# A change to a kernel

A Trainium2 kernel in Tile for eight cores. Each change is traced through the code before it is run; then its result is given, and at the end why.

## The reference

~~~python
import numpy as np
import jax
import jax.numpy as jnp
def _softmax(x, axis=-1):
    return jax.nn.softmax(x, axis=axis)
def _gelu(x):
    return jax.nn.gelu(x, approximate=True)
def _silu(x):
    return jax.nn.silu(x)
def _sigmoid(x):
    return jax.nn.sigmoid(x)
def _layernorm(x, axis=-1, eps=1e-05):
    m = jnp.mean(x, axis=axis, keepdims=True)
    v = jnp.var(x, axis=axis, keepdims=True)
    return (x - m) / jnp.sqrt(v + eps)
def _scatter_add(tgt, idx, src, axis=0):
    return tgt.at[idx].add(src)
def _segment_sum(src, seg, n):
    return jax.ops.segment_sum(src, seg, n)
kernel_name = 'mk_seq_preln_d1_jaxref_r4_2909f6'
def setup_float32(seed: int=0):
    np.random.seed(seed)
    _w = jnp.asarray
    def _L0_attn_setup():
        import jax, jax.numpy as jnp
        import numpy as np
        B, S, D, H = (2, 512, 256, 16)
        HD = D // H
        key = jax.random.key(0)
        k0, k1, k2 = jax.random.split(key, 3)
        return {'x': jax.random.normal(k0, (B, S, D), jnp.float32), 'qkv_w': jax.random.normal(k1, (D, 3 * D), jnp.float32) / np.sqrt(D).astype(np.float32), 'qkv_b': jnp.zeros((3 * D,), jnp.float32), 'out_w': jax.random.normal(k2, (D, D), jnp.float32) / np.sqrt(D).astype(np.float32), 'out_b': jnp.zeros((D,), jnp.float32)}
    _L0_attn_in = _L0_attn_setup()
    def _L0_ffn_setup():
        import jax, jax.numpy as jnp
        import numpy as np
        B, L, D = (2, 256, 256)
        HID, E, K = (512, 8, 2)
        key = jax.random.key(0)
        ks = jax.random.split(key, 4)
        std = 0.02
        return {'x': jax.random.normal(ks[0], (B, L, D), dtype=jnp.float32), 'router_scale': jnp.ones((D,), dtype=jnp.float32), 'router_w': jax.random.normal(ks[1], (D, E), dtype=jnp.float32) * std, 'gating_w': jax.random.normal(ks[2], (E, 2, HID, D), dtype=jnp.float32) * std, 'linear_w': jax.random.normal(ks[3], (E, HID, D), dtype=jnp.float32) * std, 'per_expert_scale': jnp.ones((E,), dtype=jnp.float32)}
    _L0_ffn_in = _L0_ffn_setup()
    _d = {'L0_attn_x': _L0_attn_in['x'], 'L0_attn_qkv_w': _L0_attn_in['qkv_w'], 'L0_attn_qkv_b': _L0_attn_in['qkv_b'], 'L0_attn_out_w': _L0_attn_in['out_w'], 'L0_attn_out_b': _L0_attn_in['out_b'], 'L0_ffn_router_scale': _L0_ffn_in['router_scale'], 'L0_ffn_router_w': _L0_ffn_in['router_w'], 'L0_ffn_gating_w': _L0_ffn_in['gating_w'], 'L0_ffn_linear_w': _L0_ffn_in['linear_w'], 'L0_ffn_per_expert_scale': _L0_ffn_in['per_expert_scale']}
    _x0 = _d['L0_attn_x']
    _d['L0_attn_x'] = jax.random.normal(jax.random.fold_in(jax.random.key(0), 1), (8, 1024, 256), dtype=_x0.dtype)
    del _x0
    return _d
def reference_float32(L0_attn_x, L0_attn_qkv_w, L0_attn_qkv_b, L0_attn_out_w, L0_attn_out_b, L0_ffn_router_scale, L0_ffn_router_w, L0_ffn_gating_w, L0_ffn_linear_w, L0_ffn_per_expert_scale):
    def _L0_attn_ref(x, qkv_w, qkv_b, out_w, out_b):
        import jax, jax.numpy as jnp
        import numpy as np
        B, S, D, H = (2, 512, 256, 16)
        HD = D // H
        b, s, d = x.shape
        h, hd = (H, d // H)
        scale = 1.0 / np.sqrt(hd).astype(np.float32)
        qkv = (x @ qkv_w + qkv_b).reshape(b, s, 3, h, hd)
        q, k, v = (qkv[:, :, 0], qkv[:, :, 1], qkv[:, :, 2])
        logits = jnp.einsum('bqhd,bkhd->bhqk', q, k)
        causal_mask = jnp.triu(jnp.ones((s, s), bool), 1)
        logits = jnp.where(causal_mask, -jnp.inf, logits) * scale
        att = jax.nn.softmax(logits, axis=-1)
        out = jnp.einsum('bhqk,bkhd->bqhd', att, v).reshape(b, s, d)
        return out @ out_w + out_b
    def _L0_ffn_ref(x, router_scale, router_w, gating_w, linear_w, per_expert_scale):
        import jax, jax.numpy as jnp
        import numpy as np
        B, L, D = (2, 256, 256)
        HID, E, K = (512, 8, 2)
        d = x.shape[-1]
        var = jnp.mean(jnp.square(x), axis=-1, keepdims=True)
        r_in = x * jax.lax.rsqrt(var + 1e-06)
        r_in = r_in * jax.lax.rsqrt(jnp.array(d, dtype=r_in.dtype)) * router_scale
        logits = jnp.dot(r_in, router_w).astype(jnp.float32)
        probs = jax.nn.softmax(logits, axis=-1)
        _, top_k_idx = jax.lax.top_k(logits, K)
        indicator = jax.nn.one_hot(top_k_idx, probs.shape[-1], dtype=probs.dtype)
        gate_weights = indicator.sum(axis=-2) * probs
        renorm = jnp.sum(gate_weights, axis=-1, keepdims=True)
        renorm = jnp.where(renorm > 0.0, renorm, 1.0)
        weights = probs / renorm
        top_k_w = jnp.take_along_axis(weights, top_k_idx, axis=-1)
        combine = jnp.einsum('blke,blk->ble', indicator, top_k_w)
        combine = combine * per_expert_scale
        gate0 = jnp.einsum('bld,ehd->bleh', x, gating_w[:, 0])
        gate1 = jnp.einsum('bld,ehd->bleh', x, gating_w[:, 1])
        act = jax.nn.gelu(gate0) * gate1
        out = jnp.einsum('bleh,ehd,ble->bld', act, linear_w, combine)
        return out.astype(x.dtype)
    x = L0_attn_x
    x = x + _L0_attn_ref(_layernorm(x, axis=-1), L0_attn_qkv_w, L0_attn_qkv_b, L0_attn_out_w, L0_attn_out_b)
    x = x + _L0_ffn_ref(_layernorm(x, axis=-1), L0_ffn_router_scale, L0_ffn_router_w, L0_ffn_gating_w, L0_ffn_linear_w, L0_ffn_per_expert_scale)
    return x
_drawn_inputs = setup_float32
def setup_float32(seed=0):
    import zlib
    import numpy as np
    out = dict(_drawn_inputs(seed))
    spreads = {'L0_attn_qkv_b': (0.0, 0.1),
     'L0_attn_out_b': (0.0, 0.1),
     'L0_ffn_router_scale': (1.0, 0.6),
     'L0_ffn_per_expert_scale': (1.0, 0.6)}
    factors = {'L0_ffn_router_w': 3.619, 'L0_ffn_gating_w': 3.128, 'L0_ffn_linear_w': 3.125}
    for name, (base, spread) in spreads.items():
        noise = np.random.default_rng([zlib.crc32(name.encode()), seed]).standard_normal(out[name].shape)
        drawn = base * np.exp(spread * noise) if base else spread * noise
        out[name] = jnp.asarray(drawn.astype(out[name].dtype))
    for name, factor in factors.items():
        out[name] = (out[name] * factor).astype(out[name].dtype)
    return out
def setup_inputs():
    return {k: jnp.asarray(v).astype(jnp.bfloat16) for k, v in setup_float32(0).items()}
def reference(**inputs):
    out = reference_float32(**{k: v.astype(jnp.float32) for k, v in inputs.items()})
    return jax.tree.map(lambda v: v.astype(jnp.bfloat16), out)
~~~

## The kernel

This version passes the check below.

~~~python
import concourse.bass as bass
import concourse.tile as tile
from concourse import mybir
BF = mybir.dt.bfloat16
HF = mybir.dt.float16
F32 = mybir.dt.float32
I32 = mybir.dt.int32
U32 = mybir.dt.uint32
ALU = mybir.AluOpType
ACT = mybir.ActivationFunctionType
ET = mybir.EngineType
NT = 1024
D = 256
H = 16
HD = 16
E = 8
HID = 512
CH = 256
NCH = NT // CH
C = 128
def input_shard_spec():
    return {"L0_attn_x": (("core_a", "core_b", "hbm"), None, None)}
def bcast(ap, n):
    return ap.unsqueeze(len(ap.shape)).to_broadcast(list(ap.shape) + [n])
class K:
    def __init__(self, tc, ins, outs):
        self.tc, self.nc, self.ins, self.outs = tc, tc.nc, ins, outs
    def run(self):
        tc = self.tc
        with (
            tc.sbuf_pool(name="const", bufs=1) as self.cp,
            tc.sbuf_pool(name="work", bufs=2) as self.wp,
            tc.psum_pool(name="ps", bufs=3) as self.ps,
            tc.psum_pool(name="pm", bufs=2) as self.pm,
        ):
            self.setup()
            self.load_x()
            self.load_w()
            for t in range(NCH):
                self.qkv(t)
            for t in range(NCH):
                self.attn(t)
                self.post(t)
                if t > 0:
                    self.moe(t - 1)
                    self.send(t - 1)
            self.moe(NCH - 1)
            self.send(NCH - 1)
    def t(self, pool, shape, dt, name, **kw):
        return pool.tile(shape, dt, name=name, tag=kw.pop("tag", name), **kw)
    def setup(self):
        nc, cp = self.nc, self.cp
        self.ident = self.t(cp, [128, 128], HF, "ident")
        nc.gpsimd.memset(self.ident[:], 1.0)
        nc.gpsimd.affine_select(out=self.ident[:], in_=self.ident[:], compare_op=ALU.is_equal, fill=0.0,
                                base=0, pattern=[[-1, 128]], channel_multiplier=1)
        self.ident32 = self.t(cp, [128, 128], F32, "ident32")
        nc.vector.tensor_copy(self.ident32[:], self.ident[:])
        self.tri = self.t(cp, [128, 128], BF, "tri")
        nc.gpsimd.memset(self.tri[:], 1.0)
        nc.gpsimd.affine_select(out=self.tri[:], in_=self.tri[:], compare_op=ALU.is_gt, fill=0.0,
                                base=0, pattern=[[1, 128]], channel_multiplier=-1)
        self.ones = self.t(cp, [128, 128], BF, "ones")
        nc.vector.memset(self.ones[:], 1.0)
        self.mhalf = self.t(cp, [128, 8], F32, "mhalf")
        nc.vector.memset(self.mhalf[:], -0.5)
        pid_i = self.t(cp, [128, 1], I32, "pid_i")
        nc.gpsimd.iota(pid_i[:], pattern=[[0, 1]], base=0, channel_multiplier=1)
        pid_b = self.t(cp, [128, 1], I32, "pid_b")
        nc.vector.tensor_scalar(pid_b[:], pid_i[:], 16, None, op0=ALU.bitwise_and)
        self.par = self.t(cp, [128, 2], F32, "par")
        nc.vector.tensor_scalar(self.par[:, 0:1], pid_b[:], 0, None, op0=ALU.is_equal)
        nc.vector.tensor_scalar(self.par[:, 1:2], pid_b[:], 16, None, op0=ALU.is_equal)
        io_i = self.t(cp, [128, 8], I32, "io_i")
        nc.gpsimd.iota(io_i[:], pattern=[[1, 8]], base=0, channel_multiplier=0)
        self.iota8 = self.t(cp, [128, 8], F32, "iota8")
        nc.vector.tensor_copy(self.iota8[:], io_i[:])
        self.ebase = self.t(cp, [128, 8], F32, "ebase")
        nc.vector.tensor_scalar(self.ebase[:], self.iota8[:], float(C), None, op0=ALU.mult)
    def load_x(self):
        nc, cp = self.nc, self.cp
        x = self.ins["L0_attn_x"]
        self.x = []
        for t in range(NCH):
            xt = self.t(cp, [128, 2, D], BF, f"x{t}")
            nc.sync.dma_start(out=xt[:], in_=x[0, t * CH:(t + 1) * CH, :].rearrange("(j p) d -> p j d", p=128))
            self.x.append(xt)
    def load_w(self):
        nc, cp, ins = self.nc, self.cp, self.ins
        self.wqkv = self.t(cp, [128, 2, 768], BF, "wqkv")
        nc.scalar.dma_start(out=self.wqkv[:], in_=ins["L0_attn_qkv_w"].rearrange("(k p) n -> p k n", p=128))
        qb = self.t(cp, [128, 6], BF, "qb")
        nc.scalar.dma_start(out=qb[:], in_=ins["L0_attn_qkv_b"].rearrange("(c p) -> p c", p=128), allow_slow_non_contiguous=True)
        self.qb = self.t(cp, [128, 6], F32, "qb32")
        nc.vector.tensor_copy(self.qb[:], qb[:])
        self.kbm = self.t(cp, [128, 2, 2], F32, "kbm")
        for p in range(2):
            for g in range(2):
                nc.vector.tensor_mul(self.kbm[:, p, g:g + 1], self.qb[:, 2 + g:3 + g], self.par[:, p:p + 1])
        self.wo = self.t(cp, [128, 2, D], BF, "wo")
        nc.scalar.dma_start(out=self.wo[:], in_=ins["L0_attn_out_w"].rearrange("(k p) n -> p k n", p=128))
        ob = self.t(cp, [1, D], BF, "ob")
        nc.scalar.dma_start(out=ob[:], in_=ins["L0_attn_out_b"][:].unsqueeze(0))
        vb = self.t(cp, [128, 2], BF, "vb")
        nc.vector.tensor_copy(vb[:], qb[:, 4:6])
        pb = self.t(self.pm, [1, 512], F32, "pb", tag="m")
        for k in range(2):
            nc.tensor.matmul(pb[:, 0:D], lhsT=vb[:, k:k + 1], rhs=self.wo[:, k, :], start=(k == 0), stop=(k == 1))
        ob32 = self.t(cp, [1, D], F32, "ob32")
        nc.vector.tensor_tensor(ob32[:], pb[:, 0:D], ob[:], op=ALU.add)
        self.obh = self.t(cp, [1, D], BF, "obh")
        self.obl = self.t(cp, [1, D], BF, "obl")
        nc.vector.tensor_copy(self.obh[:], ob32[:])
        nc.vector.tensor_tensor(self.obl[:], ob32[:], self.obh[:], op=ALU.subtract)
        rw = self.t(cp, [128, 2, E], BF, "rw")
        nc.scalar.dma_start(out=rw[:], in_=ins["L0_ffn_router_w"].rearrange("(k p) e -> p k e", p=128))
        rsc = self.t(cp, [128, 2], BF, "rsc")
        nc.scalar.dma_start(out=rsc[:], in_=ins["L0_ffn_router_scale"].rearrange("(k p) -> p k", p=128), allow_slow_non_contiguous=True)
        self.wr = self.t(cp, [128, 2, E], F32, "wr")
        for k in range(2):
            nc.vector.tensor_scalar(self.wr[:, k, :], rw[:, k, :], rsc[:, k:k + 1], 1.0 / 16.0, op0=ALU.mult, op1=ALU.mult)
        pes = self.t(cp, [1, E], BF, "pes")
        nc.scalar.dma_start(out=pes[:], in_=ins["L0_ffn_per_expert_scale"][:].unsqueeze(0))
        pp = self.t(self.pm, [128, 512], F32, "pp", tag="m")
        nc.tensor.matmul(pp[:, 0:E], lhsT=self.ones[0:1, :], rhs=pes[:], start=True, stop=True)
        self.pes = self.t(cp, [128, E], F32, "pes32")
        nc.vector.tensor_copy(self.pes[:], pp[:, 0:E])
        self.wg = [[None, None] for _ in range(E)]
        self.wl = []
        gw = ins["L0_ffn_gating_w"]
        for e in range(E):
            for g in range(2):
                w = self.t(cp, [128, 2, HID], BF, f"wg{e}_{g}")
                nc.sync.dma_start_transpose(out=w[:], in_=gw[e, g, :, :])
                self.wg[e][g] = w
        for e in range(E):
            w = self.t(cp, [128, 4, D], BF, f"wl{e}")
            nc.sync.dma_start(out=w[:], in_=ins["L0_ffn_linear_w"][e].rearrange("(m p) d -> p m d", p=128))
            self.wl.append(w)
        zero = self.t(cp, [128, 8 * D], HF, "zero")
        nc.gpsimd.memset(zero[:], 0.0)
        self.xg, self.yg = [], []
        for t in range(NCH):
            xg = nc.dram_tensor(f"xg{t}", [E * C, D], HF)
            yg = nc.dram_tensor(f"yg{t}", [E * C, D], BF)
            nc.sync.dma_start(out=xg[:, :].rearrange("(p j) d -> p (j d)", p=128), in_=zero[:])
            self.xg.append(xg)
            self.yg.append(yg)
        self.qT, self.kT, self.v = {}, {}, {}
        self.x2, self.slot, self.wt = {}, {}, {}
        self.sc = {}
    def ln(self, xin, n, name):
        nc, wp = self.nc, self.wp
        mv = self.t(wp, [128, n, 2], F32, name + "mv")
        for j in range(n):
            st = self.t(wp, [128, 6], F32, name + "st", bufs=4)
            nc.vector.bn_stats(st[:], xin(j))
            nc.vector.bn_aggr(mv[:, j, :], st[:])
        ve = self.t(wp, [128, n], F32, name + "ve")
        nc.gpsimd.tensor_scalar(ve[:], mv[:, :, 1], 1e-5, None, op0=ALU.add)
        rs = self.t(wp, [128, n], F32, name + "rs")
        nc.gpsimd.tensor_tensor(rs[:], ve[:], self.mhalf[:, 0:n], op=ALU.pow)
        return mv, rs
    def qkv(self, t):
        nc, wp, cp = self.nc, self.wp, self.cp
        xt = self.x[t]
        mv, rs = self.ln(lambda j: xt[:, j, :], 2, "a")
        h = self.t(wp, [128, 2, D], HF, "h")
        for j in range(2):
            nc.vector.tensor_scalar(h[:, j, :], xt[:, j, :], mv[:, j, 0:1], rs[:, j:j + 1], op0=ALU.subtract, op1=ALU.mult)
        pt = self.t(self.pm, [128, 2, 2, 128], HF, "pt", tag="m")
        for j in range(2):
            for k in range(2):
                nc.tensor.transpose(pt[:, k, j, :], h[:, j, k * 128:(k + 1) * 128], self.ident[:])
        hT = self.t(wp, [128, 2, CH], HF, "hT")
        nc.vector.tensor_copy(hT[:], pt[:].rearrange("p k j q -> p k (j q)"))
        qT = self.t(cp, [128, 2, CH], HF, f"qT{t}")
        kT = self.t(cp, [128, 2, 2, CH], HF, f"kT{t}")
        v = self.t(cp, [128, 2, H, HD + 1], HF, f"v{t}")
        nc.gpsimd.memset(v[:, :, :, HD:HD + 1], 1.0)
        pq = self.t(self.pm, [128, 2, CH], F32, "pq", tag="m")
        for g in range(2):
            for k in range(2):
                nc.tensor.matmul(pq[:, g, :], lhsT=self.wqkv[:, k, g * 128:(g + 1) * 128], rhs=hT[:, k, :], start=(k == 0), stop=(k == 1))
        for g in range(2):
            nc.scalar.activation(qT[:, g, :], pq[:, g, :], ACT.Identity, bias=self.qb[:, g:g + 1])
        pk = self.t(self.pm, [128, 2, CH], F32, "pk", tag="m")
        for g in range(2):
            for k in range(2):
                nc.tensor.matmul(pk[:, g, :], lhsT=self.wqkv[:, k, 256 + g * 128:256 + (g + 1) * 128], rhs=hT[:, k, :], start=(k == 0), stop=(k == 1))
        for g in range(2):
            for p in range(2):
                nc.vector.tensor_scalar(kT[:, p, g, :], pk[:, g, :], self.par[:, p:p + 1], self.kbm[:, p, g:g + 1], op0=ALU.mult, op1=ALU.add)
        pv = self.t(self.pm, [128, 2, D], F32, "pv", tag="m")
        for j in range(2):
            for k in range(2):
                nc.tensor.matmul(pv[:, j, :], lhsT=hT[:, k, j * 128:(j + 1) * 128], rhs=self.wqkv[:, k, 512:768], start=(k == 0), stop=(k == 1))
        nc.vector.tensor_copy(v[:, :, :, 0:HD], pv[:].rearrange("p j (h d) -> p j h d", h=H))
        self.qT[t], self.kT[t], self.v[t] = qT, kT, v
    def attn(self, t):
        nc, wp = self.nc, self.wp
        qT = self.qT[t]
        at = self.t(wp, [128, 2, D], HF, "at")
        for G in range(2):
            for par in range(2):
                P = {}
                for c in range(t + 1):
                    w = 512 if c < t else 384
                    for half in range(2):
                        s_ps = self.t(self.ps, [128, 2, 512], F32, "s", tag="s")
                        for s2 in range(2):
                            s = half * 2 + s2
                            r = slice(32 * s, 32 * s + 32)
                            nc.tensor.matmul(s_ps[:, s2, 0:256], lhsT=self.kT[c][r, par, G, 0:128], rhs=qT[r, G, :],
                                             start=True, stop=True, tile_position=(32 * s, 0))
                            lo = 0 if c < t else 128
                            nc.tensor.matmul(s_ps[:, s2, 256:256 + 256 - lo], lhsT=self.kT[c][r, par, G, 128:256], rhs=qT[r, G, lo:256],
                                             start=True, stop=True, tile_position=(32 * s, 0))
                        p_sb = self.t(wp, [128, 2, 512], HF, "p", bufs=12)
                        nc.scalar.activation(p_sb[:, :, 0:w], s_ps[:, :, 0:w], ACT.Exp, scale=0.25, bias=-2.0)
                        if c == t:
                            dv = p_sb[:].rearrange("p s (a b) -> p s a b", a=2)[:, :, :, 0:128]
                            nc.gpsimd.affine_select(out=dv, in_=dv, compare_op=ALU.is_ge, fill=0.0, base=0,
                                                    pattern=[[0, 2], [0, 2], [1, 128]], channel_multiplier=-1)
                        P[(c, half)] = p_sb
                acc = self.t(self.pm, [128, 2, 4, HD + 1], F32, "acc", tag="m")
                for s in range(4):
                    hh = 8 * G + 2 * s + par
                    for qb in range(2):
                        n = 2 * t + qb + 1
                        for kb in range(n):
                            c, j = kb // 2, kb % 2
                            if c < t:
                                off = j * 256 + qb * 128
                            else:
                                off = (qb * 128) if j == 0 else 256
                            nc.tensor.matmul(acc[:, qb, s, :], lhsT=P[(c, s // 2)][:, s % 2, off:off + 128],
                                             rhs=self.v[c][:, j, hh, :], start=(kb == 0), stop=(kb == n - 1))
                rec = self.t(wp, [128, 2, 4], F32, "rec")
                nc.vector.reciprocal(rec[:], acc[:, :, :, HD])
                av = at[:].rearrange("p j (g s a d) -> p j g s a d", g=2, s=4, a=2)[:, :, G, :, par, :]
                nc.vector.tensor_tensor(av, acc[:, :, :, 0:HD], bcast(rec[:], HD), op=ALU.mult)
        self.at = at
    def post(self, t):
        nc, wp, cp = self.nc, self.wp, self.cp
        at = self.at
        pt = self.t(self.pm, [128, 2, 2, 128], HF, "pt2", tag="m")
        for j in range(2):
            for k in range(2):
                nc.tensor.transpose(pt[:, k, j, :], at[:, j, k * 128:(k + 1) * 128], self.ident[:])
        aT = self.t(wp, [128, 2, CH], HF, "aT")
        nc.vector.tensor_copy(aT[:], pt[:].rearrange("p k j q -> p k (j q)"))
        po = self.t(self.pm, [128, 2, D], F32, "po", tag="m")
        for j in range(2):
            nc.tensor.matmul(po[:, j, :], lhsT=self.ones[0:1, :], rhs=self.obh[:], start=True, stop=False)
            nc.tensor.matmul(po[:, j, :], lhsT=self.ones[0:1, :], rhs=self.obl[:], start=False, stop=False)
            for k in range(2):
                nc.tensor.matmul(po[:, j, :], lhsT=aT[:, k, j * 128:(j + 1) * 128], rhs=self.wo[:, k, :], start=False, stop=(k == 1))
        x2 = self.t(wp, [128, 2, D], F32, "x2", bufs=3)
        nc.vector.tensor_tensor(x2[:], po[:], self.x[t][:], op=ALU.add)
        self.x2[t] = x2
        mv, rs = self.ln(lambda j: x2[:, j, :], 2, "b")
        h32 = self.t(wp, [128, 2, D], F32, "h32")
        hb = self.t(wp, [128, 2, D], HF, "hb")
        for j in range(2):
            nc.vector.tensor_scalar(h32[:, j, :], x2[:, j, :], mv[:, j, 0:1], rs[:, j:j + 1], op0=ALU.subtract, op1=ALU.mult)
        nc.vector.tensor_copy(hb[:], h32[:])
        rr = self.t(wp, [128, 2], F32, "rr")
        nc.gpsimd.tensor_tensor(rr[:], rs[:], rs[:], op=ALU.mult)
        nc.gpsimd.tensor_tensor(rr[:], rr[:], mv[:, :, 1], op=ALU.mult)
        nc.gpsimd.tensor_scalar(rr[:], rr[:], 1e-6, None, op0=ALU.add)
        nc.gpsimd.tensor_tensor(rr[:], rr[:], self.mhalf[:, 0:2], op=ALU.pow)
        p32 = self.t(self.pm, [128, 2, 2, 128], F32, "p32", tag="m")
        for j in range(2):
            for k in range(2):
                nc.tensor.transpose(p32[:, k, j, :], h32[:, j, k * 128:(k + 1) * 128], self.ident32[:])
        h32T = self.t(wp, [128, 2, CH], F32, "h32T")
        nc.vector.tensor_copy(h32T[:], p32[:].rearrange("p k j q -> p k (j q)"))
        pl = self.t(self.pm, [128, 4, 2, 8], F32, "pl", tag="m")
        for j in range(2):
            for k in range(2):
                nc.tensor.matmul(pl[:, 0, j, :], lhsT=h32T[:, k, j * 128:(j + 1) * 128], rhs=self.wr[:, k, :], start=(k == 0), stop=(k == 1))
        lg = self.t(wp, [128, 2, 8], F32, "lg")
        nc.vector.tensor_copy(lg[:], pl[:, 0, :, :])
        m8 = self.t(wp, [128, 2, 8], F32, "m8")
        i8 = self.t(wp, [128, 2, 8], U32, "i8")
        for j in range(2):
            nc.vector.max(m8[:, j, :], lg[:, j, :])
            nc.vector.max_index(i8[:, j, :], m8[:, j, :], lg[:, j, :])
        i2 = self.t(wp, [128, 2, 2], F32, "i2")
        nc.vector.tensor_copy(i2[:], i8[:, :, 0:2])
        mk = self.t(wp, [128, 2, 2, 8], F32, "mk")
        nc.vector.tensor_tensor(mk[:], self.iota8[:].unsqueeze(1).unsqueeze(1).to_broadcast([128, 2, 2, 8]), bcast(i2[:], 8), op=ALU.is_equal)
        sel = self.t(wp, [128, 2, 8], BF, "sel")
        nc.vector.tensor_tensor(sel[:], mk[:, :, 0, :], mk[:, :, 1, :], op=ALU.add)
        pc = self.t(self.pm, [128, 2, 8], F32, "pc", tag="m")
        nc.tensor.matmul(pc[:, 0, :], lhsT=self.tri[:], rhs=sel[:, 0, :], start=True, stop=True)
        nc.tensor.matmul(pc[:, 1, :], lhsT=self.ones[:], rhs=sel[:, 0, :], start=True, stop=False)
        nc.tensor.matmul(pc[:, 1, :], lhsT=self.tri[:], rhs=sel[:, 1, :], start=False, stop=True)
        ps_ = self.t(wp, [128, 2, 8], F32, "pos")
        nc.vector.tensor_scalar(ps_[:], pc[:], float(C), 1.0e6, op0=ALU.is_ge, op1=ALU.mult)
        nc.vector.tensor_tensor(ps_[:], ps_[:], pc[:], op=ALU.add)
        nc.vector.tensor_tensor(ps_[:], ps_[:], self.ebase[:].unsqueeze(1).to_broadcast([128, 2, 8]), op=ALU.add)
        tmp = self.t(wp, [128, 2, 2, 8], F32, "tmp")
        nc.vector.tensor_tensor(tmp[:], mk[:], ps_[:].unsqueeze(2).to_broadcast([128, 2, 2, 8]), op=ALU.mult)
        sl = self.t(wp, [128, 2, 2], F32, "sl")
        nc.vector.tensor_reduce(sl[:], tmp[:], axis=mybir.AxisListType.X, op=ALU.add)
        slot = self.t(wp, [128, 4], U32, "slot", bufs=3)
        nc.vector.tensor_copy(slot[:], sl[:].rearrange("p j w -> p (j w)"))
        self.slot[t] = slot
        scat = []
        for j in range(2):
            for w in range(2):
                ins_ = nc.gpsimd.indirect_dma_start(
                    out=self.xg[t][:, :], out_offset=bass.IndirectOffsetOnAxis(ap=slot[:, 2 * j + w:2 * j + w + 1], axis=0),
                    in_=hb[:, j, :], in_offset=None, bounds_check=E * C - 1, oob_is_err=False)
                for prev in scat:
                    self.tc.declare_no_dep(ins_.ins, prev.ins, reason="rows of two scatters never coincide")
                scat.append(ins_)
        wt = self.t(wp, [128, 2, 2], F32, "wt", bufs=3)
        dl = self.t(wp, [128, 2], F32, "dl")
        nc.vector.tensor_tensor(dl[:], m8[:, :, 1], m8[:, :, 0], op=ALU.subtract)
        nc.vector.tensor_tensor(dl[:], dl[:], rr[:], op=ALU.mult)
        ex = self.t(wp, [128, 2], F32, "ex")
        nc.scalar.activation(ex[:], dl[:], ACT.Exp)
        dn = self.t(wp, [128, 2], F32, "dn")
        nc.vector.tensor_scalar(dn[:], ex[:], 1.0, None, op0=ALU.add)
        nc.vector.reciprocal(wt[:, :, 0], dn[:])
        nc.vector.tensor_tensor(wt[:, :, 1], wt[:, :, 0], ex[:], op=ALU.mult)
        tmp2 = self.t(wp, [128, 2, 2, 8], F32, "tmp2")
        nc.vector.tensor_tensor(tmp2[:], mk[:], self.pes[:].unsqueeze(1).unsqueeze(1).to_broadcast([128, 2, 2, 8]), op=ALU.mult)
        pe = self.t(wp, [128, 2, 2], F32, "pe")
        nc.vector.tensor_reduce(pe[:], tmp2[:], axis=mybir.AxisListType.X, op=ALU.add)
        nc.vector.tensor_tensor(wt[:], wt[:], pe[:], op=ALU.mult)
        self.wt[t] = wt
    def moe(self, t):
        nc, wp, cp = self.nc, self.wp, self.cp
        S = E * C
        nb = S // 128
        xs = self.t(wp, [128, nb, D], HF, "xs", bufs=1)
        nc.sync.dma_start(out=xs[:], in_=self.xg[t][:, :].rearrange("(b p) d -> p b d", p=128))
        xT = self.t(wp, [128, 2, S], HF, "xT")
        for k in range(2):
            pt = self.t(self.pm, [128, nb, 128], HF, "pt3", tag="m")
            for b in range(nb):
                nc.tensor.transpose(pt[:, b, :], xs[:, b, k * 128:(k + 1) * 128], self.ident[:])
            nc.vector.tensor_copy(xT[:, k, :], pt[:].rearrange("p b q -> p (b q)"))
        g0 = self.t(wp, [128, E, 4, C], BF, "g0", bufs=1)
        for e in range(E):
            pg = self.t(self.pm, [128, 4, C], F32, "pg", tag="m")
            for m in range(4):
                for k in range(2):
                    nc.tensor.matmul(pg[:, m, :], lhsT=self.wg[e][0][:, k, m * 128:(m + 1) * 128], rhs=xT[:, k, e * C:(e + 1) * C], start=(k == 0), stop=(k == 1))
            nc.vector.tensor_copy(g0[:, e, :, :], pg[:])
        ge = self.t(wp, [128, E, 4, C], BF, "ge", bufs=1)
        nc.scalar.activation(ge[:], g0[:], ACT.Gelu_apprx_tanh)
        ys = self.t(wp, [C, E, D], BF, "ys")
        for e2 in range(E // 2):
            py = self.t(self.pm, [C, 2, D], F32, "py", tag="m")
            for i in range(2):
                e = e2 * 2 + i
                pg = self.t(self.pm, [128, 4, C], F32, "pg1", tag="m")
                for m in range(4):
                    for k in range(2):
                        nc.tensor.matmul(pg[:, m, :], lhsT=self.wg[e][1][:, k, m * 128:(m + 1) * 128], rhs=xT[:, k, e * C:(e + 1) * C], start=(k == 0), stop=(k == 1))
                ac = self.t(wp, [128, 4, C], BF, "ac", bufs=3)
                nc.vector.tensor_tensor(ac[:], pg[:], ge[:, e, :, :], op=ALU.mult)
                for m in range(4):
                    nc.tensor.matmul(py[:, i, :], lhsT=ac[:, m, :], rhs=self.wl[e][:, m, :], start=(m == 0), stop=(m == 3))
            nc.vector.tensor_copy(ys[:, 2 * e2:2 * e2 + 2, :], py[:])
        nc.sync.dma_start(out=self.yg[t][:, :].rearrange("(e c) d -> c e d", e=E), in_=ys[:])
        slot, wt, x2 = self.slot[t], self.wt[t], self.x2[t]
        res = self.t(wp, [128, 2, D], BF, "res")
        for j in range(2):
            g = []
            for w in range(2):
                gt = self.t(wp, [128, D], BF, f"gt{w}", bufs=4)
                nc.gpsimd.indirect_dma_start(
                    out=gt[:], out_offset=None, in_=self.yg[t][:, :],
                    in_offset=bass.IndirectOffsetOnAxis(ap=slot[:, 2 * j + w:2 * j + w + 1], axis=0),
                    bounds_check=E * C - 1, oob_is_err=False)
                g.append(gt)
            y = self.t(wp, [128, D], F32, "y")
            nc.vector.scalar_tensor_tensor(y[:], g[0][:], wt[:, j, 0:1], x2[:, j, :], op0=ALU.mult, op1=ALU.add)
            nc.vector.scalar_tensor_tensor(res[:, j, :], g[1][:], wt[:, j, 1:2], y[:], op0=ALU.mult, op1=ALU.add)
        self.res = res
    def send(self, t):
        nc, tc, wp = self.nc, self.tc, self.wp
        res = self.res
        ev = self.t(wp, [128, 8, 2, D], BF, "ev")
        with tc.collective(replica_groups=[list(range(8))], shared_outs=[ev[:]], sems=1) as cc:
            (recv,) = cc.sems
            cc.remote_dma_broadcast_einops(ev[:].rearrange("p r j d -> p r (j d)"), res[:].rearrange("p j d -> p (j d)"), remote_sem=recv, repeat="R p f -> S p R f")
            cc.wait_inc(recv, 16, acquire=[ev[:]])
        out = self.outs[0]
        for j in range(2):
            nc.sync.dma_start(out=out[:, t * CH + j * 128:t * CH + (j + 1) * 128, :].rearrange("r p d -> p r d"), in_=ev[:, :, j, :])
def kernel(tc, ins, outs):
    K(tc, ins, outs).run()
~~~

## The check

Each version is built for the chip and then run in the instruction-level simulator with its race detector on. The run must end, and the outputs must be finite and agree with the reference within bounds. A version can fail by a data race, a semaphore race, a deadlock, NaN or inf, wrong values, a read of memory that it has not written, or a refusal by the build. The simulator fills memory that was never written with NaN and refuses most reads of bytes that still belong to an earlier tile. Tile gives a tile its slot at its first write; tiles of one tag take their slots in the order in which the code first writes them, while other ready work may be reordered; a deadlock over slots is found when the kernel is built.

## Change 1, to the kernel above

~~~diff
--- before.py
+++ after.py
@@ -33,19 +33,56 @@
             tc.psum_pool(name="ps", bufs=3) as self.ps,
             tc.psum_pool(name="pm", bufs=2) as self.pm,
         ):
+            self.load_x()
             self.setup()
-            self.load_x()
             self.load_w()
-            for t in range(NCH):
-                self.qkv(t)
-            for t in range(NCH):
-                self.attn(t)
-                self.post(t)
-                if t > 0:
-                    self.moe(t - 1)
-                    self.send(t - 1)
-            self.moe(NCH - 1)
-            self.send(NCH - 1)
+            self.load_w2()
+            with tc.manual_schedule():
+                self.program()
+    def program(self):
+        q = [self.qkv(0), self.qkv(1)]
+        while q:
+            q = [g for g in q if next(g, 0) is None]
+        batches = []
+        for t in range(NCH):
+            for G in range(2):
+                for par in range(2):
+                    for c in [t] + list(range(t)):
+                        batches.append((t, G, par, c))
+        nb = len(batches)
+        units = []
+        chains = []
+        qk = [self.qkv(2), self.qkv(3)]
+        def do_av(n):
+            t, G, par, c = batches[n]
+            if n + 1 == nb or batches[n + 1][1:3] != (G, par) or batches[n + 1][0] != t:
+                self.av(t, G, par)
+                if n + 1 == nb or batches[n + 1][0] != t:
+                    chains.append(self.post(t, self.at[t], units, chains))
+        self.scores(batches[0])
+        for n, (t, G, par, c) in enumerate(batches):
+            if n + 1 < nb:
+                tn = batches[n + 1][0]
+                if tn != t and tn >= 2:
+                    for _ in qk[tn - 2]:
+                        pass
+                self.scores(batches[n + 1])
+            if n > 0:
+                do_av(n - 1)
+            if t < 2:
+                next(qk[t], 0)
+            len0 = len(chains)
+            chains[:] = [g for g in list(chains) if next(g, 0) is None] + chains[len0:]
+            left = nb - n
+            k = -(-len(units) // left) if t < 3 else -(-len(units) // left)
+            for _ in range(min(len(units), max(2, min(k, 4)))):
+                units.pop(0)()
+        do_av(nb - 1)
+        while chains or units:
+            if units:
+                units.pop(0)()
+            len0 = len(chains)
+            chains[:] = [g for g in list(chains) if next(g, 0) is None] + chains[len0:]
     def t(self, pool, shape, dt, name, **kw):
         return pool.tile(shape, dt, name=name, tag=kw.pop("tag", name), **kw)
     def setup(self):
@@ -125,6 +162,8 @@
         nc.tensor.matmul(pp[:, 0:E], lhsT=self.ones[0:1, :], rhs=pes[:], start=True, stop=True)
         self.pes = self.t(cp, [128, E], F32, "pes32")
         nc.vector.tensor_copy(self.pes[:], pp[:, 0:E])
+    def load_w2(self):
+        nc, cp, ins = self.nc, self.cp, self.ins
         self.wg = [[None, None] for _ in range(E)]
         self.wl = []
         gw = ins["L0_ffn_gating_w"]
@@ -148,7 +187,8 @@
             self.yg.append(yg)
         self.qT, self.kT, self.v = {}, {}, {}
         self.x2, self.slot, self.wt = {}, {}, {}
-        self.sc = {}
+        self.at = {}
+        self.P = {}
     def ln(self, xin, n, name):
         nc, wp = self.nc, self.wp
         mv = self.t(wp, [128, n, 2], F32, name + "mv")
@@ -168,12 +208,14 @@
         h = self.t(wp, [128, 2, D], HF, "h")
         for j in range(2):
             nc.vector.tensor_scalar(h[:, j, :], xt[:, j, :], mv[:, j, 0:1], rs[:, j:j + 1], op0=ALU.subtract, op1=ALU.mult)
+        yield
         pt = self.t(self.pm, [128, 2, 2, 128], HF, "pt", tag="m")
         for j in range(2):
             for k in range(2):
                 nc.tensor.transpose(pt[:, k, j, :], h[:, j, k * 128:(k + 1) * 128], self.ident[:])
         hT = self.t(wp, [128, 2, CH], HF, "hT")
         nc.vector.tensor_copy(hT[:], pt[:].rearrange("p k j q -> p k (j q)"))
+        yield
         qT = self.t(cp, [128, 2, CH], HF, f"qT{t}")
         kT = self.t(cp, [128, 2, 2, CH], HF, f"kT{t}")
         v = self.t(cp, [128, 2, H, HD + 1], HF, f"v{t}")
@@ -184,6 +226,7 @@
                 nc.tensor.matmul(pq[:, g, :], lhsT=self.wqkv[:, k, g * 128:(g + 1) * 128], rhs=hT[:, k, :], start=(k == 0), stop=(k == 1))
         for g in range(2):
             nc.scalar.activation(qT[:, g, :], pq[:, g, :], ACT.Identity, bias=self.qb[:, g:g + 1])
+        yield
         pk = self.t(self.pm, [128, 2, CH], F32, "pk", tag="m")
         for g in range(2):
             for k in range(2):
@@ -191,75 +234,76 @@
         for g in range(2):
             for p in range(2):
                 nc.vector.tensor_scalar(kT[:, p, g, :], pk[:, g, :], self.par[:, p:p + 1], self.kbm[:, p, g:g + 1], op0=ALU.mult, op1=ALU.add)
+        yield
         pv = self.t(self.pm, [128, 2, D], F32, "pv", tag="m")
         for j in range(2):
             for k in range(2):
                 nc.tensor.matmul(pv[:, j, :], lhsT=hT[:, k, j * 128:(j + 1) * 128], rhs=self.wqkv[:, k, 512:768], start=(k == 0), stop=(k == 1))
         nc.vector.tensor_copy(v[:, :, :, 0:HD], pv[:].rearrange("p j (h d) -> p j h d", h=H))
         self.qT[t], self.kT[t], self.v[t] = qT, kT, v
-    def attn(self, t):
+    def scores(self, bt):
         nc, wp = self.nc, self.wp
+        t, G, par, c = bt
         qT = self.qT[t]
-        at = self.t(wp, [128, 2, D], HF, "at")
-        for G in range(2):
-            for par in range(2):
-                P = {}
-                for c in range(t + 1):
-                    w = 512 if c < t else 384
-                    for half in range(2):
-                        s_ps = self.t(self.ps, [128, 2, 512], F32, "s", tag="s")
-                        for s2 in range(2):
-                            s = half * 2 + s2
-                            r = slice(32 * s, 32 * s + 32)
-                            nc.tensor.matmul(s_ps[:, s2, 0:256], lhsT=self.kT[c][r, par, G, 0:128], rhs=qT[r, G, :],
-                                             start=True, stop=True, tile_position=(32 * s, 0))
-                            lo = 0 if c < t else 128
-                            nc.tensor.matmul(s_ps[:, s2, 256:256 + 256 - lo], lhsT=self.kT[c][r, par, G, 128:256], rhs=qT[r, G, lo:256],
-                                             start=True, stop=True, tile_position=(32 * s, 0))
-                        p_sb = self.t(wp, [128, 2, 512], HF, "p", bufs=12)
-                        nc.scalar.activation(p_sb[:, :, 0:w], s_ps[:, :, 0:w], ACT.Exp, scale=0.25, bias=-2.0)
-                        if c == t:
-                            dv = p_sb[:].rearrange("p s (a b) -> p s a b", a=2)[:, :, :, 0:128]
-                            nc.gpsimd.affine_select(out=dv, in_=dv, compare_op=ALU.is_ge, fill=0.0, base=0,
-                                                    pattern=[[0, 2], [0, 2], [1, 128]], channel_multiplier=-1)
-                        P[(c, half)] = p_sb
-                acc = self.t(self.pm, [128, 2, 4, HD + 1], F32, "acc", tag="m")
-                for s in range(4):
-                    hh = 8 * G + 2 * s + par
-                    for qb in range(2):
-                        n = 2 * t + qb + 1
-                        for kb in range(n):
-                            c, j = kb // 2, kb % 2
-                            if c < t:
-                                off = j * 256 + qb * 128
-                            else:
-                                off = (qb * 128) if j == 0 else 256
-                            nc.tensor.matmul(acc[:, qb, s, :], lhsT=P[(c, s // 2)][:, s % 2, off:off + 128],
-                                             rhs=self.v[c][:, j, hh, :], start=(kb == 0), stop=(kb == n - 1))
-                rec = self.t(wp, [128, 2, 4], F32, "rec")
-                nc.vector.reciprocal(rec[:], acc[:, :, :, HD])
-                av = at[:].rearrange("p j (g s a d) -> p j g s a d", g=2, s=4, a=2)[:, :, G, :, par, :]
-                nc.vector.tensor_tensor(av, acc[:, :, :, 0:HD], bcast(rec[:], HD), op=ALU.mult)
-        self.at = at
-    def post(self, t):
+        w = 512 if c < t else 384
+        lo = 0 if c < t else 128
+        for half in range(2):
+            s_ps = self.t(self.ps, [128, 2, 512], F32, "s", tag="s")
+            for kb in range(2):
+                for s2 in range(2):
+                    s = half * 2 + s2
+                    r = slice(32 * s, 32 * s + 32)
+                    o = slice(0, 256) if kb == 0 else slice(256, 512 - lo)
+                    nc.tensor.matmul(s_ps[:, s2, o], lhsT=self.kT[c][r, par, G, kb * 128:(kb + 1) * 128],
+                                     rhs=qT[r, G, (lo if kb else 0):256], start=True, stop=True, tile_position=(32 * s, 0))
+            p_sb = self.t(wp, [128, 2, 512], HF, "p", bufs=14)
+            nc.scalar.activation(p_sb[:, :, 0:w], s_ps[:, :, 0:w], ACT.Exp, scale=0.25, bias=-2.0)
+            if c == t:
+                dv = p_sb[:].rearrange("p s (a b) -> p s a b", a=2)[:, :, :, 0:128]
+                nc.gpsimd.affine_select(out=dv, in_=dv, compare_op=ALU.is_ge, fill=0.0, base=0,
+                                        pattern=[[0, 2], [0, 2], [1, 128]], channel_multiplier=-1)
+            self.P[(t, G, par, c, half)] = p_sb
+    def av(self, t, G, par):
+        nc, wp = self.nc, self.wp
+        P = self.P
+        if t not in self.at:
+            self.at[t] = self.t(wp, [128, 2, D], HF, "at")
+        at = self.at[t]
+        acc = self.t(self.pm, [128, 2, 4, HD + 1], F32, "acc", tag="m")
+        for s in range(4):
+            hh = 8 * G + 2 * s + par
+            for qb in range(2):
+                kbs = [2 * t + j for j in range(qb + 1)] + list(range(2 * t))
+                for i, kb in enumerate(kbs):
+                    c, j = kb // 2, kb % 2
+                    off = (j * 256 + qb * 128) if c < t else (qb * 128 if j == 0 else 256)
+                    nc.tensor.matmul(acc[:, qb, s, :], lhsT=P[(t, G, par, c, s // 2)][:, s % 2, off:off + 128],
+                                     rhs=self.v[c][:, j, hh, :], start=(i == 0), stop=(i == len(kbs) - 1))
+        rec = self.t(wp, [128, 2, 4], F32, "rec")
+        nc.vector.reciprocal(rec[:], acc[:, :, :, HD])
+        av = at[:].rearrange("p j (g s a d) -> p j g s a d", g=2, s=4, a=2)[:, :, G, :, par, :]
+        nc.vector.tensor_tensor(av, acc[:, :, :, 0:HD], bcast(rec[:], HD), op=ALU.mult)
+    def post(self, t, at, units, chains):
         nc, wp, cp = self.nc, self.wp, self.cp
-        at = self.at
         pt = self.t(self.pm, [128, 2, 2, 128], HF, "pt2", tag="m")
         for j in range(2):
             for k in range(2):
                 nc.tensor.transpose(pt[:, k, j, :], at[:, j, k * 128:(k + 1) * 128], self.ident[:])
         aT = self.t(wp, [128, 2, CH], HF, "aT")
         nc.vector.tensor_copy(aT[:], pt[:].rearrange("p k j q -> p k (j q)"))
+        yield
         po = self.t(self.pm, [128, 2, D], F32, "po", tag="m")
         for j in range(2):
             nc.tensor.matmul(po[:, j, :], lhsT=self.ones[0:1, :], rhs=self.obh[:], start=True, stop=False)
             nc.tensor.matmul(po[:, j, :], lhsT=self.ones[0:1, :], rhs=self.obl[:], start=False, stop=False)
             for k in range(2):
                 nc.tensor.matmul(po[:, j, :], lhsT=aT[:, k, j * 128:(j + 1) * 128], rhs=self.wo[:, k, :], start=False, stop=(k == 1))
-        x2 = self.t(wp, [128, 2, D], F32, "x2", bufs=3)
+        yield
+        x2 = self.t(wp, [128, 2, D], F32, "x2", bufs=4)
         nc.vector.tensor_tensor(x2[:], po[:], self.x[t][:], op=ALU.add)
         self.x2[t] = x2
         mv, rs = self.ln(lambda j: x2[:, j, :], 2, "b")
+        yield
         h32 = self.t(wp, [128, 2, D], F32, "h32")
         hb = self.t(wp, [128, 2, D], HF, "hb")
         for j in range(2):
@@ -270,18 +314,21 @@
         nc.gpsimd.tensor_tensor(rr[:], rr[:], mv[:, :, 1], op=ALU.mult)
         nc.gpsimd.tensor_scalar(rr[:], rr[:], 1e-6, None, op0=ALU.add)
         nc.gpsimd.tensor_tensor(rr[:], rr[:], self.mhalf[:, 0:2], op=ALU.pow)
+        yield
         p32 = self.t(self.pm, [128, 2, 2, 128], F32, "p32", tag="m")
         for j in range(2):
             for k in range(2):
                 nc.tensor.transpose(p32[:, k, j, :], h32[:, j, k * 128:(k + 1) * 128], self.ident32[:])
         h32T = self.t(wp, [128, 2, CH], F32, "h32T")
         nc.vector.tensor_copy(h32T[:], p32[:].rearrange("p k j q -> p k (j q)"))
+        yield
         pl = self.t(self.pm, [128, 4, 2, 8], F32, "pl", tag="m")
         for j in range(2):
             for k in range(2):
                 nc.tensor.matmul(pl[:, 0, j, :], lhsT=h32T[:, k, j * 128:(j + 1) * 128], rhs=self.wr[:, k, :], start=(k == 0), stop=(k == 1))
         lg = self.t(wp, [128, 2, 8], F32, "lg")
         nc.vector.tensor_copy(lg[:], pl[:, 0, :, :])
+        yield
         m8 = self.t(wp, [128, 2, 8], F32, "m8")
         i8 = self.t(wp, [128, 2, 8], U32, "i8")
         for j in range(2):
@@ -293,6 +340,7 @@
         nc.vector.tensor_tensor(mk[:], self.iota8[:].unsqueeze(1).unsqueeze(1).to_broadcast([128, 2, 2, 8]), bcast(i2[:], 8), op=ALU.is_equal)
         sel = self.t(wp, [128, 2, 8], BF, "sel")
         nc.vector.tensor_tensor(sel[:], mk[:, :, 0, :], mk[:, :, 1, :], op=ALU.add)
+        yield
         pc = self.t(self.pm, [128, 2, 8], F32, "pc", tag="m")
         nc.tensor.matmul(pc[:, 0, :], lhsT=self.tri[:], rhs=sel[:, 0, :], start=True, stop=True)
         nc.tensor.matmul(pc[:, 1, :], lhsT=self.ones[:], rhs=sel[:, 0, :], start=True, stop=False)
@@ -305,9 +353,10 @@
         nc.vector.tensor_tensor(tmp[:], mk[:], ps_[:].unsqueeze(2).to_broadcast([128, 2, 2, 8]), op=ALU.mult)
         sl = self.t(wp, [128, 2, 2], F32, "sl")
         nc.vector.tensor_reduce(sl[:], tmp[:], axis=mybir.AxisListType.X, op=ALU.add)
-        slot = self.t(wp, [128, 4], U32, "slot", bufs=3)
+        slot = self.t(wp, [128, 4], U32, "slot", bufs=4)
         nc.vector.tensor_copy(slot[:], sl[:].rearrange("p j w -> p (j w)"))
         self.slot[t] = slot
+        yield
         scat = []
         for j in range(2):
             for w in range(2):
@@ -317,7 +366,7 @@
                 for prev in scat:
                     self.tc.declare_no_dep(ins_.ins, prev.ins, reason="rows of two scatters never coincide")
                 scat.append(ins_)
-        wt = self.t(wp, [128, 2, 2], F32, "wt", bufs=3)
+        wt = self.t(wp, [128, 2, 2], F32, "wt", bufs=4)
         dl = self.t(wp, [128, 2], F32, "dl")
         nc.vector.tensor_tensor(dl[:], m8[:, :, 1], m8[:, :, 0], op=ALU.subtract)
         nc.vector.tensor_tensor(dl[:], dl[:], rr[:], op=ALU.mult)
@@ -333,65 +382,106 @@
         nc.vector.tensor_reduce(pe[:], tmp2[:], axis=mybir.AxisListType.X, op=ALU.add)
         nc.vector.tensor_tensor(wt[:], wt[:], pe[:], op=ALU.mult)
         self.wt[t] = wt
-    def moe(self, t):
-        nc, wp, cp = self.nc, self.wp, self.cp
+        yield
+        xs = self.t(wp, [128, E * C // 128, D], HF, "xs", bufs=1)
+        nc.sync.dma_start(out=xs[:], in_=self.xg[t][:, :].rearrange("(b p) d -> p b d", p=128))
+        for _ in range(3):
+            yield
+        units.extend(self.moe(t, xs, chains))
+    def moe(self, t, xs, chains):
+        nc, wp = self.nc, self.wp
         S = E * C
         nb = S // 128
-        xs = self.t(wp, [128, nb, D], HF, "xs", bufs=1)
-        nc.sync.dma_start(out=xs[:], in_=self.xg[t][:, :].rearrange("(b p) d -> p b d", p=128))
+        us = []
         xT = self.t(wp, [128, 2, S], HF, "xT")
-        for k in range(2):
+        ge = self.t(wp, [128, E, 4, C], BF, "ge", bufs=1)
+        ys = self.t(wp, [C, E, D], BF, "ys")
+        last = t == NCH - 1
+        def tr(k):
             pt = self.t(self.pm, [128, nb, 128], HF, "pt3", tag="m")
             for b in range(nb):
                 nc.tensor.transpose(pt[:, b, :], xs[:, b, k * 128:(k + 1) * 128], self.ident[:])
             nc.vector.tensor_copy(xT[:, k, :], pt[:].rearrange("p b q -> p (b q)"))
-        g0 = self.t(wp, [128, E, 4, C], BF, "g0", bufs=1)
-        for e in range(E):
-            pg = self.t(self.pm, [128, 4, C], F32, "pg", tag="m")
+        def gate(e, g, pg):
             for m in range(4):
                 for k in range(2):
-                    nc.tensor.matmul(pg[:, m, :], lhsT=self.wg[e][0][:, k, m * 128:(m + 1) * 128], rhs=xT[:, k, e * C:(e + 1) * C], start=(k == 0), stop=(k == 1))
-            nc.vector.tensor_copy(g0[:, e, :, :], pg[:])
-        ge = self.t(wp, [128, E, 4, C], BF, "ge", bufs=1)
-        nc.scalar.activation(ge[:], g0[:], ACT.Gelu_apprx_tanh)
-        ys = self.t(wp, [C, E, D], BF, "ys")
-        for e2 in range(E // 2):
-            py = self.t(self.pm, [C, 2, D], F32, "py", tag="m")
-            for i in range(2):
-                e = e2 * 2 + i
-                pg = self.t(self.pm, [128, 4, C], F32, "pg1", tag="m")
-                for m in range(4):
-                    for k in range(2):
-                        nc.tensor.matmul(pg[:, m, :], lhsT=self.wg[e][1][:, k, m * 128:(m + 1) * 128], rhs=xT[:, k, e * C:(e + 1) * C], start=(k == 0), stop=(k == 1))
-                ac = self.t(wp, [128, 4, C], BF, "ac", bufs=3)
-                nc.vector.tensor_tensor(ac[:], pg[:], ge[:, e, :, :], op=ALU.mult)
-                for m in range(4):
-                    nc.tensor.matmul(py[:, i, :], lhsT=ac[:, m, :], rhs=self.wl[e][:, m, :], start=(m == 0), stop=(m == 3))
-            nc.vector.tensor_copy(ys[:, 2 * e2:2 * e2 + 2, :], py[:])
-        nc.sync.dma_start(out=self.yg[t][:, :].rearrange("(e c) d -> c e d", e=E), in_=ys[:])
+                    nc.tensor.matmul(pg[:, m * C:(m + 1) * C], lhsT=self.wg[e][g][:, k, m * 128:(m + 1) * 128], rhs=xT[:, k, e * C:(e + 1) * C],
+                                     start=(k == 0), stop=(k == 1))
+        def gate0():
+            for e in range(E):
+                pg = self.t(self.pm, [128, 4 * C], F32, "pg", tag="m")
+                gate(e, 0, pg)
+                nc.scalar.activation(ge[:, e, :, :].rearrange("p m c -> p (m c)"), pg[:], ACT.Gelu_apprx_tanh)
+        acs, pys = {}, {}
+        def gate1(e):
+            pg = self.t(self.pm, [128, 4 * C], F32, "pg1", tag="m")
+            gate(e, 1, pg)
+            mul(e, pg[:])
+        def mul(e, pg):
+            ac = self.t(wp, [128, 4, C], BF, "ac", bufs=3)
+            nc.vector.tensor_tensor(ac[:].rearrange("p m c -> p (m c)"), pg, ge[:, e, :, :].rearrange("p m c -> p (m c)"), op=ALU.mult)
+            acs[e] = ac
+        def both(e):
+            pg = self.t(self.ps, [128, 2, 512], F32, "pg2", tag="s")
+            gate(e, 0, pg[:, 0, :])
+            nc.scalar.activation(ge[:, e, :, :].rearrange("p m c -> p (m c)"), pg[:, 0, :], ACT.Gelu_apprx_tanh)
+            gate(e, 1, pg[:, 1, :])
+            mul(e, pg[:, 1, :])
+        def down(e):
+            if e % 2 == 0:
+                pys[e // 2] = self.t(self.pm, [C, 2, D], F32, "py", tag="m")
+            py = pys[e // 2]
+            for m in range(4):
+                nc.tensor.matmul(py[:, e % 2, :], lhsT=acs[e][:, m, :], rhs=self.wl[e][:, m, :], start=(m == 0), stop=(m == 3))
+            if e % 2 == 1:
+                nc.vector.tensor_copy(ys[:, e - 1:e + 1, :], py[:])
+            if e == E - 1:
+                nc.sync.dma_start(out=self.yg[t][:, :].rearrange("(e c) d -> c e d", e=E), in_=ys[:])
+                chains.append(self.combine(t))
+        us.append(lambda: tr(0))
+        us.append(lambda: tr(1))
+        if last:
+            seq = []
+            for e in range(E + 2):
+                if e < E:
+                    seq.append((both, e))
+                if e >= 2:
+                    seq.append((down, e - 2))
+        else:
+            us.append(gate0)
+            seq = []
+            for e in range(0, E, 2):
+                seq += [(gate1, e), (gate1, e + 1), (down, e), (down, e + 1)]
+        for f, e in seq:
+            us.append(lambda f=f, e=e: f(e))
+        return us
+    def combine(self, t):
+        nc, tc, wp = self.nc, self.tc, self.wp
+        yield
         slot, wt, x2 = self.slot[t], self.wt[t], self.x2[t]
         res = self.t(wp, [128, 2, D], BF, "res")
-        for j in range(2):
-            g = []
+        g = {}
+        for j in range(2):
             for w in range(2):
                 gt = self.t(wp, [128, D], BF, f"gt{w}", bufs=4)
                 nc.gpsimd.indirect_dma_start(
                     out=gt[:], out_offset=None, in_=self.yg[t][:, :],
                     in_offset=bass.IndirectOffsetOnAxis(ap=slot[:, 2 * j + w:2 * j + w + 1], axis=0),
                     bounds_check=E * C - 1, oob_is_err=False)
-                g.append(gt)
+                g[j, w] = gt
+        yield
+        yield
+        for j in range(2):
             y = self.t(wp, [128, D], F32, "y")
-            nc.vector.scalar_tensor_tensor(y[:], g[0][:], wt[:, j, 0:1], x2[:, j, :], op0=ALU.mult, op1=ALU.add)
-            nc.vector.scalar_tensor_tensor(res[:, j, :], g[1][:], wt[:, j, 1:2], y[:], op0=ALU.mult, op1=ALU.add)
-        self.res = res
-    def send(self, t):
-        nc, tc, wp = self.nc, self.tc, self.wp
-        res = self.res
+            nc.vector.scalar_tensor_tensor(y[:], g[j, 0][:], wt[:, j, 0:1], x2[:, j, :], op0=ALU.mult, op1=ALU.add)
+            nc.vector.scalar_tensor_tensor(res[:, j, :], g[j, 1][:], wt[:, j, 1:2], y[:], op0=ALU.mult, op1=ALU.add)
         ev = self.t(wp, [128, 8, 2, D], BF, "ev")
         with tc.collective(replica_groups=[list(range(8))], shared_outs=[ev[:]], sems=1) as cc:
             (recv,) = cc.sems
             cc.remote_dma_broadcast_einops(ev[:].rearrange("p r j d -> p r (j d)"), res[:].rearrange("p j d -> p (j d)"), remote_sem=recv, repeat="R p f -> S p R f")
             cc.wait_inc(recv, 16, acquire=[ev[:]])
+        for _ in range(4):
+            yield
         out = self.outs[0]
         for j in range(2):
             nc.sync.dma_start(out=out[:, t * CH + j * 128:t * CH + (j + 1) * 128, :].rearrange("r p d -> p r d"), in_=ev[:, :, j, :])
~~~

### Trace

1. The hunks in diff order.
- `run`: `load_x` moves before `setup`; `load_w` is split; the main program sits in `tc.manual_schedule()`.
- `program`: generators for `qkv` and `post`, a list of `units`, and a one-batch look-ahead for scores.
- `load_w2`: holds the expert weights, `xg`/`yg` and the dictionaries; adds `self.at` and `self.P`, drops `self.sc`.
- `qkv`: four yields.
- `scores`/`av`: `p` goes from 12 to 14 buffers, the diagonal chunk comes first, and `at` becomes per-t.
- `post`: yields, with `po` open across one; `x2`, `slot`, `wt` get 4 buffers; `xs` is loaded here.
- `moe`: closures; `g0` removed, Gelu reads PSUM; `both` uses tag "s".
- `combine`: gathers, collective and stores, with yields.

2. Names. `load_x` touches only `cp` and `ins`, both ready. `self.qT`, `self.kT`, `self.v` are created in `load_w2`, before `program`. `self.sc` has no reader left. `self.at[t]` is set in `av` before `self.post(t, self.at[t], ...)`. No name is missing.

3. Is every kT/v present before its scores? The first loop drains `qkv(0)` and `qkv(1)`. Batches are 4, 8, 12, 16: t=0 is n 0-3, t=1 is 4-11, t=2 is 12-23, t=3 is 24-39. `qkv(2)` has five segments: four run at n=0..3, and the fifth at n=11 by `for _ in qk[tn - 2]`, before `scores(batches[12])`. `qkv(3)` starts at n=4 and finishes at n=8. `hT` has two slots: the one of `qkv(2)` stays live from n=1 to n=11, and `qkv(3)` takes the other at n=5. That holds.

4. `p` slots. At iteration n, `scores(n+1)` precedes `do_av(n-1)`. For t=3 a group is 4 batches = 8 tiles. When `av` closes the group at n-1, batches n and n+1 have added 4, so 12 are live at most. With `bufs=14` no exp waits on an `av` emitted after it.

5. Score layout. For c==t, kb=1 writes `slice(256, 384)` from q columns 128:256, and exp reads 0:384. The mask view covers 0:128 and 256:384, all written. `av` reads 0 or 128 for j=0 and 256 for j=1; qb=0 has `kbs=[2t]+...`, so it never wants j=1 of the diagonal. For c<t the offset `j*256+qb*128` lies inside 512. `start=(i == 0)` and `stop` follow the reordered list, so each sum is a complete group.

6. Row tiles and banks. The Trainium skill's PSUM page says that TensorE writes from different row tiles of one tiling mode into one bank × quadrant at the same time collide. `s_ps` is 4 KiB, two banks: s2=0 writes bank 0 from one row tile and s2=1 writes bank 1 from the other. The swapped kb/s2 loops keep that pairing, and the other half has its own tile. No conflict.

7. PSUM tag "m" has two slots. Which tiles stay open over a unit or yield? `po` (written in post step 2, read in step 3) and `py` (`down` even to `down` odd). Can both be open when a third tile is wanted? post(0) is born at n=4: step 2 at n=5, step 3 at n=6. post(1) is born at n=12: `po` spans n=13-14. post(2) is born at n=24: n=25-26.
- n=6: `po` open; `acc` opens and is read inside `av`; then `pq` of `qkv(3)` takes a slot; then `po` is read. One slot is always free for the short tiles, if slots come from the free pool.
- post(0) step 13 is at n=16: 19 units, 24 iterations left, so two per trip. n=16: tr0, tr1. n=17: gate0, gate1(0). n=18: gate1(1), down(0), so `py` is open. n=19: post(1) step 8 uses `pc` in the other slot, then down(1) closes. n=20 opens again and n=21 has `acc` beside it, then down(3).
- n=24: 3 old units plus 19 new, k=2: gate1(7), down(6), `py` open. n=25: `po` opens, both slots full, and the next user is down(7), which writes the existing `py` and frees it; then tr0. n=26 reads `po` before tr1.

8. After that, n=28 takes down(0), down(1) together, and the pairs stay whole to n=34. post(2) step 13 is at n=36, four units a trip: n=37 is gate1(1), down0, down1, gate1(2); n=39 ends at gate1(6). After the loop `acc` runs, then W1: gate1(7), `pt2`; W2: down(6), `po` opens; W3: down(7) closes, `po` is read. Nothing third comes in between. For the last chunk `both` uses tag "s" while `py` is open, and no other chain uses "m". No slot cycle.

9. Does the n=6 case depend on the allocator? A strictly rotating pair would hand `pq` the slot of `po`, whose read by VectorE follows the copies of `pq`'s successors in order. The Tile description speaks of a free pool with slots given at the first write, and `acc` has its last read emitted before `pq`. Under that rule it is safe; the manual mode's own allocator is not shown.

10. Single-buffer tiles. `xs`: post(1) loads at n=21, moe(0) read it at n=16; post(2) loads at n=33, moe(1) read at n=25-26; the final load follows n=36. `ge`: moe(1) writes at n=26, and the last read by moe(0) is gate1(7) at n=24; moe(3) comes after W1. `ac` in the last chunk: both0, both1, both2, down0, both3 gives three live, `bufs=3`. It fits.

11. Chains overlap in post: post(0) steps 9-13 beside post(1) steps 1-5. `hb`, `m8`, `mk`, `rr` have two slots and are last read at step 9; a third use comes from post(2), n≥27. `x2`, `slot`, `wt` have one slot per t.

12. `combine`: combine(0) is appended at n=25; gathers at n=27, collective at n=29, stores at n=33. combine(1) is appended at n=34: collective n=38, stores at W3. combine(2) is appended at W3, collective at W7, so its `ev` slot is released by stores emitted earlier. All cores run the same order, each collective has its own `sems=1` context and `acquire=[ev[:]]`, and the stores follow `wait_inc`. No cross-core cycle or stale read appears.

13. Expert path. `pg` is one 2 KiB bank; each m region is a finished group before the next `start`. `both` puts gate 0 in one bank and gate 1 in another, so ScalarE's Gelu read does not meet TensorE's later writes. ScalarE reading fp32 PSUM and writing bf16 SBUF is legal. Dropping the bf16 `g0` rounding only improves accuracy. Space: `p` +4 KiB, `x2` +2 KiB, `g0` -8 KiB; PSUM stays at 6+2 banks.

14. List handling: `units.extend` and `chains.append` act on the same lists, slice assignment keeps identity, and units append before the next `len0`. No chain is lost.

15. Weighing: no fault was found. The riskiest new access is `po` held over a yield beside `acc`/`pq` at n=6 and beside `py` at n=25; the line `nc.vector.tensor_tensor(x2[:], po[:], ...)` one step later and the even/odd `down` pairing close it. What remains is a possible slot deadlock at build. The forecast is a pass.

Verdict before the run: it passes the check (chance of passing: 83 in 100).

### Result

The version passed the check.

## Why change 1 passed

A near version gave wrong values:

~~~text
AssertionError: relative error 2.308110e-01 > 2e-2
assert 0.23081099658042037 < 0.02
~~~

From that version to this one:

~~~diff
--- before.py
+++ after.py
@@ -54,4 +54,10 @@
         chains = []
         qk = [self.qkv(2), self.qkv(3)]
+        def do_av(n):
+            t, G, par, c = batches[n]
+            if n + 1 == nb or batches[n + 1][1:3] != (G, par) or batches[n + 1][0] != t:
+                self.av(t, G, par)
+                if n + 1 == nb or batches[n + 1][0] != t:
+                    chains.append(self.post(t, self.at[t], units, chains))
         self.scores(batches[0])
         for n, (t, G, par, c) in enumerate(batches):
@@ -62,8 +68,6 @@
                         pass
                 self.scores(batches[n + 1])
-            if n + 1 == nb or batches[n + 1][1:3] != (G, par):
-                self.av(t, G, par)
-                if n + 1 == nb or batches[n + 1][0] != t:
-                    chains.append(self.post(t, self.at[t], units, chains))
+            if n > 0:
+                do_av(n - 1)
             if t < 2:
                 next(qk[t], 0)
@@ -74,4 +78,5 @@
             for _ in range(min(len(units), max(2, min(k, 4)))):
                 units.pop(0)()
+        do_av(nb - 1)
         while chains or units:
             if units:
@@ -252,5 +257,5 @@
                     nc.tensor.matmul(s_ps[:, s2, o], lhsT=self.kT[c][r, par, G, kb * 128:(kb + 1) * 128],
                                      rhs=qT[r, G, (lo if kb else 0):256], start=True, stop=True, tile_position=(32 * s, 0))
-            p_sb = self.t(wp, [128, 2, 512], HF, "p", bufs=12)
+            p_sb = self.t(wp, [128, 2, 512], HF, "p", bufs=14)
             nc.scalar.activation(p_sb[:, :, 0:w], s_ps[:, :, 0:w], ACT.Exp, scale=0.25, bias=-2.0)
             if c == t:
@@ -258,5 +263,5 @@
                 nc.gpsimd.affine_select(out=dv, in_=dv, compare_op=ALU.is_ge, fill=0.0, base=0,
                                         pattern=[[0, 2], [0, 2], [1, 128]], channel_multiplier=-1)
-            self.P[(c, half)] = p_sb
+            self.P[(t, G, par, c, half)] = p_sb
     def av(self, t, G, par):
         nc, wp = self.nc, self.wp
@@ -273,5 +278,5 @@
                     c, j = kb // 2, kb % 2
                     off = (j * 256 + qb * 128) if c < t else (qb * 128 if j == 0 else 256)
-                    nc.tensor.matmul(acc[:, qb, s, :], lhsT=P[(c, s // 2)][:, s % 2, off:off + 128],
+                    nc.tensor.matmul(acc[:, qb, s, :], lhsT=P[(t, G, par, c, s // 2)][:, s % 2, off:off + 128],
                                      rhs=self.v[c][:, j, hh, :], start=(i == 0), stop=(i == len(kbs) - 1))
         rec = self.t(wp, [128, 2, 4], F32, "rec")
~~~

The look-ahead could most easily have mixed up the probabilities. `scores(batches[n + 1])` is emitted before the `av` of an earlier group, and each group of the same t starts with the diagonal chunk c = t. What keeps it right is `self.P[(t, G, par, c, half)] = p_sb`, read back as `P[(t, G, par, c, s // 2)]`. At n=6, `scores` stores batch 7 of group (1, 0, 1) before `do_av(5)` closes group (1, 0, 0), and their keys differ.

The near version stored under `(c, half)`. When a group ended, the next group's diagonal tiles had already replaced the entries `(t, 0)` and `(t, 1)`. The Python lookup in `av` then handed TensorE the diagonal probabilities of another head set. This hits 3 of the 4 groups of each t, 12 of 16. The last group of a t escapes, because the next batch, if there is one, stores under c = t+1.

Those tiles are written and properly ordered, so neither the detector nor the NaN fill can object. Only the comparison does, with `0.23081099658042037 < 0.02`. The deciding rule comes from the code: Tile orders accesses to the tile it is given and cannot know which tile was meant. `bufs=12` was not the cause, since that order keeps at most 10 tiles live. The delayed `do_av` under the old key was not run.

On a chip. No chip run of this version is shown, and a pass in the simulator leaves that open.

The trace in hindsight. The forecast was right. Step 4 decided the slots of `p`, but no step compared the dictionary key with the look-ahead, which is the fault of the near version. Step 2 checked only that names exist.

Step 12 is false in "combine(2) is appended at W3, collective at W7". `units.pop(0)()` runs before `len0` there, so its first segment runs in W3, the gathers in W4 and the collective in W6. Its conclusion stands.

The other counts hold on recount, among them 12 live `p` tiles, step 13 of `post(0)` at n=16 and 19 units. Step 9 is false where it puts VectorE's read of `po` behind the copies of `pq`'s successors: at n=6 `pq` is read by ScalarE, and `pk`, the next tile of the tag, is copied only at n=7, after the read of `po`. Step 9 also rested on a guess about the manual mode's allocator. The pass settles that no slot deadlock arises in this build.

To carry over. When a change emits the next batch's producer before the current batch's consumer, check that the Python dictionary key holding the tiles names every loop index that can differ between the two, besides counting the slots.
